# A change to a kernel

A Trainium2 kernel in raw Bass. Each change is traced through the code before it is run; then its result is given, and at the end why.

## The inputs

The reference program's inputs, by name, type and shape:

~~~text
L0_attn_x: float32 [8, 512, 128]
L0_attn_w_qkv: float32 [128, 384]
L0_attn_w_out: float32 [128, 128]
L0_ffn_router_w: float32 [7, 128]
L0_ffn_w_gate: float32 [7, 128, 512]
L0_ffn_w_up: float32 [7, 128, 512]
L0_ffn_w_down: float32 [7, 512, 128]
L0_ffn_sw_gate: float32 [1, 128, 512]
L0_ffn_sw_up: float32 [1, 128, 512]
L0_ffn_sw_down: float32 [1, 512, 128]
L1_attn_W_qkv: float32 [384, 128]
L1_attn_W_out: float32 [128, 128]
L1_ffn_gate_W: float32 [128, 8]
L1_ffn_gate_b: float32 [8]
L1_ffn_W1: float32 [8, 128, 256]
L1_ffn_b1: float32 [8, 256]
L1_ffn_W2: float32 [8, 256, 128]
L1_ffn_b2: float32 [8, 128]
L1_ffn_ln_gamma: float32 [128]
L1_ffn_ln_beta: float32 [128]
~~~

## The kernel

This version passes the check below. Parts that the changes do not touch are left out, as marked.

~~~python
import struct
from contextlib import ExitStack
import concourse.bass as bass
from concourse import mybir
F32 = mybir.dt.float32
BF16 = mybir.dt.bfloat16
U32 = mybir.dt.uint32
I32 = mybir.dt.int32
ALU = mybir.AluOpType
ACT = mybir.ActivationFunctionType
AX = mybir.AxisListType
P = 128
D = 128
S = 512
B = 8
# ... lines 16 to 19 left out
NG = H // HG
# ... lines 21 to 138 left out
def attention(nc, X, const, w, scratch, causal, due=None, gate=None, routed=None):
    L = "c" if causal else "w"
# ... lines 141 to 143 left out
    R = 2 if causal else NT + 1
# ... lines 145 to 147 left out
    LATE = (0, 3) if causal else (2, 2, 2, 0)
# ... lines 149 to 152 left out
    NE = 2 * HG if causal else 10
    VC = 0 if causal else KC
    with nc.cleanup_on_exit(), ExitStack() as ctx:
        def sb(name, shape, dt=F32):
            return ctx.enter_context(nc.sbuf_tensor(L + name, shape, dt))
        def sem(name):
            return nc.alloc_semaphore(name=L + name)
        QS = sb("qs", [P, H, S], BF16)
        KS = sb("ks", [P, H, S], BF16)
        E = routed.E if causal else sb("e", [P, NE, 2 * S])
# ... lines 163 to 178 left out
        if not causal:
            M = sb("m", [P, 2, HG, NT, NT * DIL])
            MD = sb("md", [P, HG, NT, NT * DIL])
        NM = sb("nm", [P, 2, SHIFTS * HG, NT]) if causal else sb("nm", [P, SHIFTS * HG, NT])
# ... lines 183 to 196 left out
        BOTH = sb("both", [P, 2, S])
        ON = BOTH[:, 0, :].rearrange("p (t d) -> p t d", t=NT)
        OT = BOTH[:, 1, :]
        NONES = 2 * NG if causal else 1
        ST = ctx.enter_context(nc.psum_tensor(L + "st", [P, 2, 2 * S], F32))
        SM = ctx.enter_context(nc.psum_tensor(L + "sm", [P, 2, S], F32))
        OA = ctx.enter_context(nc.psum_tensor(L + "oa", [P, S], F32))
        MI = ctx.enter_context(nc.psum_tensor(L + "mi", [P, S], F32))
# ... lines 205 to 214 left out
        s_xt = sem("xt")
# ... lines 216 to 226 left out
        s_st = sem("st")
# ... lines 228 to 246 left out
        if causal:
            WG, WU, WD, XB, WS, YS, SOURCE, s_in = (routed.WG, routed.WU, routed.WD, routed.XB, routed.WS, routed.YS, routed.SOURCE,
# ... lines 249 to 251 left out
            UP = ST[:, :, :].rearrange("p i (w f) -> p i w f", w=2)
            TX, Y = OA[:, 0:P], MI[:, 0:D]
            s_out = [sem(f"out{q}") for q in range(RING0)]
            s_tx, s_rx, s_up, s_sg, s_h, s_y, s_ys = (sem(n) for n in ("stx", "srx", "sup", "ssg", "sh", "sy", "sys"))
            s_wg, s_wu = sem("swg"), sem("swu")
            def word(eng, at):
                return eng.value_load(routed.TAB[0:1, at:at + 1], min_val=0, max_val=(1 << 18) - 1)
            def expert(word, place):
                return (word >> (EBITS * (place + 2))) & (TOP - 1)
# ... lines 261 to 266 left out
        if gate:
# ... lines 268 to 275 left out
            s_gw = sem("gw")
# ... lines 277 to 296 left out
            marks = {}
# ... lines 298 to 305 left out
        def loaded(b):
            return 16 * (2 * SPLIT * (b + 1) + (0 if causal else b))
# ... lines 308 to 408 left out
        SEQ = {"block", "pow", "cast", "ones", "marks", "fill", "results", "early", "norm_stats", "norm_rows", "xT", "proj", "rot", "join", "part1", "left1", "part2", "left2",
# ... lines 410 to 451 left out
        def walk(eng, handlers):
            turn = -1
            for e in order:
                turn += e[0] in BANK
                if e[0] == "ready" and eng is nc.tensor:
# ... lines 457 to 461 left out
                    eng.wait_ge(s_ones, NONES)
# ... lines 463 to 465 left out
                if e[0] in BANK and eng is nc.tensor and turn and not own:
                    eng.wait_ge(*emptied(turn - 1))
                of = (e[1],) if e[0] in SEQ else (e[1], e[1] % NG, e[1] // NG)
# ... lines 469 to 481 left out
        def _(dve):
            def norm_stats(b, turn):
                if not due and b == 0:
                    dve.wait_ge(s_x, 16)
                if not due and b == 1:
                    dve.wait_ge(const["late"], 16 * LATER)
# ... lines 488 to 497 left out
            def norm_rows(b, turn):
# ... lines 499 to 502 left out
                if b:
                    dve.wait_ge(s_xt, b)
# ... lines 505 to 537 left out
            def smax(n, g, b, turn, j):
                hs, t = j // NT, j % NT
                dve.wait_ge(s_sm, SMU * n + j + 1)
                if causal:
# ... lines 542 to 545 left out
                    dve.tensor_reduce(NM[:, n % 2, first:first + heads, t], got, AX.X, ALU.max).then_inc(s_mx, 1)
# ... lines 547 to 552 left out
            def maxima(n, g, b, turn):
# ... lines 554 to 558 left out
                flat = M[:, n % 2, :, :, :].rearrange("p h t k -> p (h t) k")
# ... lines 560 to 566 left out
                dve.tensor_reduce(NM[:, NT * HG:(NT + 1) * HG, :], own, AX.X, ALU.max, negate=True).then_inc(s_mp, 1)
# ... lines 568 to 633 left out
            def routed_block(i, turn):
                if i + 1 < BLOCKS0:
# ... lines 636 to 639 left out
                    if j > 1:
                        dve.wait_ge(s_up, j - 1)
                    dve.tensor_copy(WS[:, j % 2, 1, :], WU[:, bass.ds(e * F0, F0)]).then_inc(s_wu, 1)
                if 0 <= i < BLOCKS0:
                    dve.wait_ge(s_sg, i + 1)
                    dve.tensor_tensor(SG[:, i % 2, :], SG[:, i % 2, :], UP[:, i % 2, 1, :], ALU.mult).then_inc(s_h, 1)
                if i > 0:
                    j = i - 1
                    dve.wait_ge(s_y, j + 1)
# ... lines 649 to 740 left out
        def _(pe):
# ... lines 742 to 760 left out
            def proj(b, turn, side):
                if not due and b == 0 and side == 0:
                    pe.wait_ge(s_w, 32)
                pe.wait_ge(s_xt, b + 1)
# ... lines 765 to 768 left out
            def rot(b, turn, side):
                pe.wait_ge(s_xt, b + 1)
# ... lines 771 to 773 left out
            def turn_rows(i):
# ... lines 775 to 777 left out
                pe.transpose(TX, XB[:, i % QUEUE0, 0:D], const["ident"]).then_inc(s_tx, 1)
            loaded_words = {}
            def routed_block(i, turn):
# ... lines 781 to 784 left out
                if 0 <= i < BLOCKS0:
                    pe.wait_ge(s_rx, i + 1)
                    if i > 1:
                        pe.wait_ge(s_h, i - 1)
# ... lines 789 to 793 left out
                    m.then_inc(s_up, 1)
                if i > 0:
                    j = i - 1
                    e = expert(loaded_words["now"], i % UN - 1)
                    pe.wait_ge(s_h, j + 1)
# ... lines 799 to 803 left out
                    m.then_inc(s_y, 1)
            def values(b, turn, which):
                pe.wait_ge(s_xt, b + 1)
# ... lines 807 to 813 left out
            def smax(n, g, b, turn, j):
                if j == 0:
                    pe.wait_ge(s_rd[g], loaded(b))
# ... lines 817 to 941 left out
            def g_count(q, turn):
                pe.wait_ge(s_r, marks["chosen", q])
# ... lines 944 to 948 left out
        def _(act):
# ... lines 950 to 953 left out
            def norm_rows(b, turn):
                if causal and b >= 2:
                    act.wait_ge(s_shift, b - 1)
                    act.wait_ge(s_xt, b)
# ... lines 958 to 985 left out
            def routed_block(i, turn):
                if i + 1 < BLOCKS0:
# ... lines 988 to 991 left out
                    if j > 1:
                        act.wait_ge(s_up, j - 1)
                    act.copy(WS[:, j % 2, 0, :], WG[:, bass.ds(e * F0, F0)]).then_inc(s_wg, 1)
                    act.wait_ge(s_tx, j + 1)
                    act.copy(RX[:, j % 2, :], TX).then_inc(s_rx, 1)
                if 0 <= i < BLOCKS0:
                    act.wait_ge(s_up, i + 1)
                    if i > 1:
                        act.wait_ge(s_y, i - 1)
                    act.activation(SG[:, i % 2, :], UP[:, i % 2, 0, :], ACT.Silu).then_inc(s_sg, 1)
# ... lines 1002 to 1047 left out
            def g_rows(b, turn):
                act.wait_ge(s_gsh, b + 1)
                room(act, b)
                for t in range(NT):
                    m = act.activation(ROWS[:, b % RING1 * NT + t, 0:D], X[:, b * NT + t, :], ACT.Identity,
                                       bias=gsh[:, b % 2, t:t + 1], scale=grs[:, b % 2, t:t + 1])
                m.then_inc(s_grow, 1)
                act.activation(ROWS[:, rows_of(b), IN_TOKEN].bitcast(U32), const["steps"][:, b * NT:(b + 1) * NT], ACT.Identity,
                               bias=const["row"]).then_inc(s_gtok, 1)
# ... lines 1057 to 1059 left out
            def g_soft(q, turn, part):
                if part == 0:
                    T = NT * (GROUPS[q][1] - GROUPS[q][0])
                    act.wait_ge(s_r, marks["less", q])
                    act.activation(route.V[:, 0:T, :], route.V[:, 0:T, :], ACT.Exp).then_inc(s_gex, 1)
            def finish(b, turn):
                act.wait_ge(s_r, marks["padded"])
                for e in range(1, NE1, 2):
                    at = act.value_load(route.PAD[0:1, 0, e:e + 1], min_val=0, max_val=TOP * CAP - P)
                    act.dma_start(gate.rounds[0][bass.ds(at, P)], gate.ZE[:, 0:IN_ROW]).then_inc(s_pad, 16)
            def g_put(q, turn):
                act.wait_ge(s_r, marks["chosen", q])
# ... lines 1072 to 1079 left out
        def _(pool):
# ... lines 1081 to 1118 left out
            def maxima(n, g, b, turn):
# ... lines 1120 to 1129 left out
                blocks = NM[:, 0:NT * HG, :].rearrange("p (w h) t -> p w (h t)", w=NT)
# ... lines 1131 to 1133 left out
                pool.tensor_tensor(LW[:, :, :], DIF[:, g, :].rearrange("p (a k) -> p a k", a=1).broadcast_to(wide),
                                   const["own"].rearrange("p (w a) -> p w a", a=1).broadcast_to(wide), ALU.mult).then_inc(s_mw, 1)
# ... lines 1136 to 1149 left out
            def fill(b, turn):
# ... lines 1151 to 1155 left out
                for val, c in layouts:
                    pool.memset(val[:, :, :, c + DH:c + OC], float(KINDS)).then_inc(s_init, 1)
            def ones(b, turn, which, g=0):
                if causal:
                    stack, value = (KS, MINUS_ONES) if which else (QS, 0.0)
                    words = stack[:, g * HG:(g + 1) * HG, :].rearrange("p h s -> p (h s)").bitcast(F32)
                    pool.memset(words, value).then_inc(s_ones, 1)
# ... lines 1163 to 1208 left out
            def loads(part, turn):
                if part == 0:
# ... lines 1211 to 1215 left out
                    pool.memset(gate.B2[:, :, :], 0.0).then_inc(s_gb2, 1)
# ... lines 1217 to 1232 left out
            def g_put(q, turn):
                pool.wait_ge(s_r, marks["placed", q])
# ... lines 1235 to 1251 left out
        def _(sp):
# ... lines 1253 to 1255 left out
            def parts_out(b, turn, side):
                if b:
                    sp.wait_ge(s_pt[side], NPT * (b + 1))
                if side == 0 and b >= 2:
                    for g in range(NG):
                        sp.wait_ge(s_rd[g], loaded(b - 2))
# ... lines 1262 to 1287 left out
            def routed_block(i, turn):
                if i > 0:
                    j = i - 1
                    sp.wait_ge(s_ys, j + 1)
                    sp.dma_start(routed.results[j * P:(j + 1) * P], YS[:, j % RING0, :]).then_inc(s_out[j % RING0], 16)
            def ones(b, turn, which, g=0):
# ... lines 1294 to 1297 left out
                ones_ = const["ones_b"][0:SPLIT, :].rearrange("p (a k) -> p a k", a=1).broadcast_to([SPLIT, H * S // P, P])
# ... lines 1299 to 1302 left out
                    sp.wait_ge(s_st, U * (n - NG + 1))
                sp.dma_start(QS[MR0:MR1, g * HG:(g + 1) * HG, :], MR[:, :]).then_inc(s_ml, 16)
                if not causal:
                    sp.dma_start(QS[DR0:DR0 + SPLIT, g * HG:(g + 1) * HG, :], MR[NT * SPLIT * HG:MROWS, :]).then_inc(s_ml, 16)
            def loads(part, turn):
                if part == 0:
                    sp.dma_start(gate.GW[:, :], gate.gate_w).then_inc(s_gload, 16)
# ... lines 1310 to 1317 stand in the diff
                    sp.wait_ge(s_gz, 3)
                    sp.dma_start(gate.rounds[0][SPARE * P:(SPARE + 1) * P], gate.ZE[:, 0:IN_ROW]).then_inc(s_gw, 16)
                    sp.dma_start(gate.rounds[1][SPARE * P:(SPARE + 1) * P], gate.ZE[:, :]).then_inc(s_gw, 16)
                if part == 2:
                    for side in range(2):
                        sp.wait_ge(s_pt[side], NPT * B)
                    sp.dma_start(gate.W2[:, :, :, :], gate.w2.rearrange("e (c h) d -> h e c d", h=P)).then_inc(s_gw, 16)
            def finish(b, turn):
                sp.wait_ge(s_r, marks["padded"])
                for e in range(0, NE1, 2):
                    at = sp.value_load(route.PAD[0:1, 0, e:e + 1], min_val=0, max_val=TOP * CAP - P)
                    sp.dma_start(gate.rounds[0][bass.ds(at, P)], gate.ZE[:, 0:IN_ROW]).then_inc(s_pad, 16)
                sp.wait_ge(s_gw, 16 * 7)
                for i in range(RING1):
                    sp.wait_ge(s_sc[i], 16 * NT * len(range(i, B, RING1)))
                sp.wait_ge(s_pad, 16 * NE1)
            walk(sp, dict(block=routed_block, parts_out=parts_out, ones=ones, stacks=stacks, rows=rows, loads=loads, finish=finish))
def constants():
# ... lines 1336 to 1340 left out
    marks = np.zeros((P, NT), np.float32)
    for i in range(SPLIT):
        marks[MR0 + i:MR0 + NT * SPLIT:SPLIT] = np.eye(NT)
    parts = {
# ... lines 1345 to 1350 left out
        "marks": marks,
# ... lines 1352 to 1361 left out
        "powers": np.tile(8.0 ** np.arange(6, dtype=np.float32), (P, 1)),
# ... lines 1363 to 1366 left out
    at, n = {}, 0
    for name, a in parts.items():
        at[name] = (n, n + a.shape[1])
        n += a.shape[1]
    return np.concatenate([a.astype(np.float32) for a in parts.values()], axis=1), at
def setup(nc, ctx, c_dram, at, x_dram, X, w0qkv, w0out, w1qkv, w1out, w1rot, s_late):
    def sb(name, shape, dt=F32):
        return ctx.enter_context(nc.sbuf_tensor(name, shape, dt))
    const = {}
    C = sb("const", [P, c_dram.shape[1]])
# ... lines 1377 to 1380 left out
    W1 = sb("w1t", [P, 3 * D])
# ... lines 1382 to 1388 left out
    def others(sp):
# ... lines 1390 to 1393 left out
        sp.dma_start(W1[:, :], w1qkv).then_inc(s_late, 16)
# ... lines 1395 to 1403 left out
    return const, {"qkv": W0, "out": WO0}, {"qkv": W1[:, :], "rot": WR1[:, :], "out": WO1[:, :]}
# ... lines 1405 to 1407 left out
NX0 = NE0 + 1
HB0 = F0 // P
NE1 = 8
F1 = 256
HB1 = F1 // P
ROUNDS = 2
BOOST = 0.5
TOP = 8
# ... lines 1416 to 1422 left out
BLOCKS1 = 40
USED1 = 39
LATER = 11
SOON1 = 4
# ... lines 1427 to 1429 left out
ROWS_PLAN = (("g_norm", 10), ("g_shift", 12), ("g_rows", 13), ("g_turn", 14), ("g_logits", 15), ("g_beta", 19))
PAIR_PLAN = ((("g_soft", 21, 0), ("g_soft", 22, 1), ("g_soft", 24, 2), ("g_soft", 27, 3), ("g_soft", 28, 4), ("g_soft", 30, 5), ("g_count", 33), ("g_place", 34), ("g_put", 37)), (39, 43, 47, 48, 48, 50, 53, 55))
SINGLE_PLAN = ((("g_soft", 20, 0), ("g_soft", 21, 1), ("g_soft", 22, 2), ("g_soft", 23, 3), ("g_soft", 25, 4), ("g_soft", 25, 5), ("g_count", 27), ("g_place", 26), ("g_put", 28)), (29, 30, 31, 31))
LOADS_PLAN = (36, 68, 228)
OUT_W = D
OUT_ROW = D + 1
# ... lines 1436 to 1441 stand in the diff
Z0 = IN_ROW
MID_ROW = Z0 + D
TT = B * NT
CAP = B * S + P
UN = 4
EBITS = 3
RBITS = 9
SPARE = TOP * CAP // P
ROWS1 = P << RBITS
NOWHERE = 1 << 17
class Steps:
    def __init__(self, eng, sem):
        self.eng, self.sem, self.n = eng, sem, 0
    def wait(self):
        if self.n:
            self.eng.wait_ge(self.sem, self.n)
# ... lines 1458 to 1464 left out
def across(x, shape):
    return x.rearrange("p (a e) -> p a e", a=1).broadcast_to(shape)
class Routing:
    def __init__(self, nc, ctx, name, const, experts, together, blocks, tiles):
        def sb(n, shape, dt=F32):
            return ctx.enter_context(nc.sbuf_tensor(name + n, shape, dt))
        self.const, self.E, self.together, self.N, self.T = const, experts, together, blocks, tiles
        self.sets = 1 if together else 2
        self.V = sb("V", [P, tiles, TOP])
        self.EQ = sb("EQ", [P, tiles, TOP])
        self.BEST = sb("BEST", [P, 2, tiles])
        self.LOW = sb("LOW", [P, tiles])
        self.HOT = sb("HOT", [P, 2, tiles, TOP])
        self.HB = sb("HB", [P, self.sets, tiles, TOP], BF16)
        self.AT = sb("AT", [P, tiles, TOP])
        self.DEST = sb("DEST", [P, 2, tiles])
        self.IDX = sb("IDX", [P, 2, tiles], U32)
        self.PAD = sb("PAD", [P, self.sets, TOP], U32)
        self.CNT = sb("CNT", [P, TOP])
        self.GT = sb("GT", [P, TOP, TT])
        self.NB = sb("NB", [P, TOP])
        self.SQ = sb("SQ", [P, TOP, TOP])
        self.END = sb("END", [P, TOP])
        self.BEG = sb("BEG", [P, TOP])
        self.K = sb("K", [P, TOP])
# ... lines 1490 to 1501 stand in the diff
        for j in range(2):
            best = self.BEST[:, j, lo:hi]
            st(dve.tensor_reduce, best, V, AX.X, ALU.max)
            st(dve.tensor_tensor, EQ, V, best.rearrange("p (t a) -> p t a", a=1).broadcast_to(wide), ALU.is_equal)
            st(dve.tensor_tensor, EQ, EQ, across(self.const["column_less"], wide), ALU.mult)
            st(dve.tensor_reduce, LOW, EQ, AX.X, ALU.min)
            n = st(dve.tensor_tensor, HOT[:, j], EQ, LOW.rearrange("p (t a) -> p t a", a=1).broadcast_to(wide),
# ... lines 1509 to 1513 left out
        if self.together:
            yield st(dve.tensor_tensor, self.HB[:, 0, lo:hi, :], HOT[:, 0], HOT[:, 1], ALU.add)
        else:
            yield st(dve.tensor_copy, self.HB[:, :, lo:hi, :], HOT)
    def count(self, pe, PO, sem, lo, hi):
        for i in range(self.sets):
            T = PO.shape[2] - 1
            pe.matmul(PO[:, i, lo:hi, :], self.const["before_b"], self.HB[:, i, lo:hi, :], start=(lo == 0 and i == 0),
                      stop=False, skip_group_check=True)
            for t in range(lo, hi):
                m = pe.matmul(PO[:, i, t + 1:T + 1, :], self.const["ones_b"],
                              self.HB[:, i, t:t + 1, :].broadcast_to([P, T - t, TOP]), start=False,
                              stop=(t == T - 1), skip_group_check=True)
        m.then_inc(sem, 1)
    def place(self, st, dve, PO, lo, hi, bases):
        wide = [P, hi - lo, TOP]
        AT, EQ = self.AT[:, lo:hi, :], self.EQ[:, lo:hi, :]
        for j in range(2):
            if j < self.sets:
                st(dve.tensor_tensor, AT, PO[:, j, lo:hi, :], across(bases[j], wide), ALU.add)
            st(dve.tensor_tensor, EQ, AT, self.HOT[:, j, lo:hi, :], ALU.mult)
            st(dve.tensor_reduce, self.DEST[:, j, lo:hi], EQ, AX.X, ALU.add)
        return st(dve.tensor_copy, self.IDX[:, :, lo:hi], self.DEST[:, :, lo:hi])
    def table(self, st, dve, i, total):
        E, N, const = self.E, self.N, self.const
        st(dve.tensor_copy, self.CNT[:, :], total)
        st(dve.tensor_tensor, self.GT[:, :, :], self.CNT[:, :].rearrange("p (e a) -> p e a", a=1).broadcast_to(
            [P, TOP, TT]), across(const["steps"], [P, TOP, TT]), ALU.is_gt)
        st(dve.tensor_reduce, self.NB[:, :], self.GT[:, :, :], AX.X, ALU.add)
        st(dve.tensor_tensor, self.SQ[:, :, :], across(self.NB[:, :], [P, TOP, TOP]),
           const["upto"].rearrange("p (a e) -> p a e", a=TOP), ALU.mult)
        st(dve.tensor_reduce, self.END[:, :], self.SQ[:, :, :], AX.X, ALU.add)
        st(dve.tensor_tensor, self.BEG[:, :], self.END[:, :], self.NB[:, :], ALU.subtract)
        yield
        st(dve.tensor_tensor, self.K[:, :], const["base_block"], self.BEG[:, :], ALU.subtract)
        shape = [P, N, E]
        block = const["block"][:, 0:N].rearrange("p (j a) -> p j a", a=1).broadcast_to(shape)
        GE, ON, RJ = (x[:, :, 0:E] for x in (self.GE, self.ON, self.RJ))
        st(dve.tensor_tensor, GE, block, across(self.END[:, 0:E], shape), ALU.is_ge)
        yield
        st(dve.tensor_tensor, ON, block, across(self.BEG[:, 0:E], shape), ALU.is_ge)
        st(dve.tensor_tensor, ON, ON, GE, ALU.subtract)
        yield
# ... lines 1557 to 1576 stand in the diff
        def sb(name, shape, dt=F32):
# ... lines 1578 to 1590 stand in the diff
        self.YS = const["w0"][:, :].rearrange("p (q d) -> p q d", d=D)
        self.s_in = [nc.alloc_semaphore(name=f"ain{q}") for q in range(QUEUE0)]
def route_and_share(nc, X, const, routed, SLOT, rows_dram, router, gate, up, down, sgate, sup, sdown):
    WG = routed.WG.rearrange("p (e f) -> p e f", e=NX0)
    WU = routed.WU.rearrange("p (e f) -> p e f", e=NX0)
    WD = routed.WD.rearrange("p (e c d) -> p e c d", e=NX0, c=HB0)
    SOURCE, XB, s_in = routed.SOURCE, routed.XB, routed.s_in
    with nc.cleanup_on_exit(), ExitStack() as ctx:
        def sb(name, shape, dt=F32):
            return ctx.enter_context(nc.sbuf_tensor("a" + name, shape, dt))
        def sem(name):
            return nc.alloc_semaphore(name="a" + name)
        def ps(name, shape):
            return ctx.enter_context(nc.psum_tensor("a" + name, shape, F32))
        route = Routing(nc, ctx, "a", const, NE0, True, BLOCKS0, TT)
        RT = sb("rt", [P, NE0])
        ROWS = sb("rows", [P, 2, TT, OUT_ROW])
        XT = sb("xT", [P, B * S])
# ... lines 1609 to 1611 left out
        WHICH = sb("which", [P, 2, TT], U32)
# ... lines 1613 to 1618 left out
        HB = sb("hb", [P, RING, BLOCKS0])
# ... lines 1620 to 1624 left out
        HT = sb("ht", [P, 3, S])
        G = ps("g", [P, 2, S])
        U = ps("u", [P, 2, S])
        Y = ps("y", [P, NT * D])
        TP = ps("tp", [P, S])
        RB = ps("rb", [P, S])
        INV = RB[:, TT * TOP:TT * TOP + BLOCKS0]
        RB = RB[:, 0:TT * TOP].rearrange("p (t e) -> p t e", e=TOP)
# ... lines 1633 to 1646 left out
        s_xt = sem("xt")
# ... lines 1648 to 1651 left out
        s_words = sem("words")
# ... lines 1653 to 1658 left out
        s_h = sem("h")
        s_y = sem("y")
        s_c = sem("c")
        K, SH = HB0, NE0
        TH = TT // 2
        marks = {}
# ... lines 1665 to 1744 left out
        def _(dve):
# ... lines 1746 to 1784 left out
            def ranks():
                both = [P, 2 * TT, TOP]
                def flat(x):
                    return x[:, :, :].rearrange("p j t -> p (j t)")
# ... lines 1789 to 1804 left out
            def slots():
                both = [P, 2 * TT, TOP]
# ... lines 1807 to 1812 left out
            def owners():
                shape = [P, BLOCKS0, TOP]
# ... lines 1815 to 1826 left out
            def words():
                W = BLOCKS0 // UN + 1
                st(dve.memset, route.EJ[:, :], 0.0)
                st.wait()
                dve.wait_ge(s_words, 1)
                st(dve.tensor_copy, route.EJ[:, 2:2 + BLOCKS0], WORDS)
                st(dve.tensor_tensor, route.WE[:, :, :], bass.AP(route.EJ, 0, [[BLOCKS0 + 2 * UN, P], [UN, W], [1, UN + 2]]),
                   const["powers"].rearrange("p (a d) -> p a d", a=1).broadcast_to([P, W, UN + 2]), ALU.mult)
                st(dve.tensor_reduce, route.WF[:, 0:W], route.WE[:, :, :], AX.X, ALU.add)
                st(dve.tensor_copy, routed.TAB[:, :], route.WF[:, 0:W])
# ... lines 1837 to 1843 left out
            def hidden(n):
                dve.wait_ge(s_sg, n + 1)
                if n > 2:
                    dve.wait_ge(s_y, n - 2)
                dve.tensor_tensor(HT[:, n % 3, :], SG[:, n % 2, :], U[:, n % 2, :], ALU.mult).then_inc(s_h, 1)
            def add(b):
                now = X[:, b * NT:(b + 1) * NT, :].rearrange("p t d -> p (t d)")
                dve.wait_ge(s_y, K * (b + 1))
                dve.wait_ge(s_xn, b + 1)
                dve.tensor_tensor(now, now, Y[:, :], ALU.add).then_inc(s_c, 1)
# ... lines 1854 to 1859 left out
        def _(sp):
            sp.dma_start(WG[:, SH, :], sgate[0]).then_inc(s_shared[0], 16)
            sp.dma_start(RT[:, :], router).then_inc(s_rw, 16)
            sp.dma_start(WU[:, SH, :], sup[0]).then_inc(s_shared[1], 16)
            sp.dma_start(WD[:, SH, :, :], sdown[0].rearrange("(c h) d -> h c d", h=P)).then_inc(s_shared[2], 16)
            for dst, routed in ((WG, gate), (WU, up)):
                sp.dma_start(dst[:, 0:NE0, :], routed.rearrange("e d h -> d e h")).then_inc(s_w, 16)
            for e in range(NE0):
                sp.dma_start(WD[:, e, :, :], down[e].rearrange("(c h) d -> h c d", h=P)).then_inc(s_w, 16)
            def place(h):
                sp.wait_ge(s_xn, (h + 1) * B // 2)
                sp.wait_ge(s_r, marks["weighed", h])
# ... lines 1872 to 1879 left out
        def _(pe):
            for _ in range(WARM0):
                pe.matmul(G[:, 0, :], const["ident"], const["cos"], start=True, stop=True)
            def turn(b):
                pe.wait_ge(s_xt0, b + 1)
                if b:
                    pe.wait_ge(s_xt, b)
# ... lines 1887 to 1889 left out
            def logits(b):
                if b == 0:
                    pe.wait_ge(s_rw, 16)
                else:
                    pe.wait_ge(s_r, marks["taken", b - 1])
                pe.wait_ge(s_xt, b + 1)
# ... lines 1896 to 1899 left out
            def count(h):
                pe.wait_ge(s_r, marks["chosen", h])
                route.count(pe, PO, s_po, h * TH, (h + 1) * TH)
            def gate_(n):
                b, k = divmod(n, K)
                if k == 0:
                    pe.wait_ge(s_xt, b + 1)
                if n > 1:
                    pe.wait_ge(s_h, n - 1)
# ... lines 1909 to 1914 left out
            def down_(n):
                b, k = divmod(n, K)
                pe.wait_ge(s_h, n + 1)
# ... lines 1918 to 1924 left out
                m.then_inc(s_y, 1)
# ... lines 1926 to 1931 left out
            def owners():
                pe.wait_ge(s_r, marks["owners"])
# ... lines 1934 to 1937 left out
        def _(act):
            def rows(b, j):
                act.wait_ge(s_sh, b + 1)
                for t in range(NT):
                    m = act.activation(ROWS[:, j, b * NT + t, 0:D], X[:, b * NT + t, :], ACT.Identity,
                                       bias=shift[:, b, t:t + 1], scale=rstd[:, b, t:t + 1])
                m.then_inc((s_xt0, s_xn)[j], 1)
            def turn(b):
                act.wait_ge(s_tp, b + 1)
                act.copy(XT[:, b * S:(b + 1) * S], TP[:, :]).then_inc(s_xt, 1)
            def weights_(h):
                w = W12[:, 1, half(h)]
                act.wait_ge(s_r, marks["apart", h])
                act.activation(w, w, ACT.Tanh, scale=0.5).then_inc(s_e, 1)
            def gate_(n):
                act.wait_ge(s_gu, n + 1)
                if n > 1:
                    act.wait_ge(s_h, n - 1)
# ... lines 1956 to 1960 left out
        def _(pool):
# ... lines 1962 to 1967 left out
            def invert(i):
                if i == 0:
                    pool.wait_ge(s_r, marks["slots"])
# ... lines 1971 to 1979 left out
            for q in range(FIRST0):
                pool.indirect_dma_start(XB[:, q, :], None, rows_dram,
                                        bass.IndirectOffsetOnAxis(ap=SOURCE[:, q:q + 1], axis=0)).then_inc(s_in[q], 16)
class Gate:
    def __init__(self, nc, ctx, const, routed, rounds, gate_w, gate_b, w1, b1, w2, b2, gamma, beta):
        def sb(name, shape, dt=F32):
            return ctx.enter_context(nc.sbuf_tensor("b" + name, shape, dt))
# ... lines 1987 to 1996 stand in the diff
        self.GB = sb("gb", [P, NE1])
        self.ROWS = routed.ROWS[:, :].rearrange("p (t n) -> p t n", n=IN_ROW)
        self.ZE = sb("ze", [P, MID_ROW])
        self.BASE = sb("base", [P, 2, 2, TOP])
        self.COUNT = sb("count", [P, 2, TOP])
        self.AT = sb("at", [P, 2, 2 * NT, TOP])
# ... lines 2003 to 2015 stand in the diff
        Q = QUEUE1
        def sb(n, shape):
            return ctx.enter_context(nc.sbuf_tensor(name + n, shape, F32))
        def sem(n):
            return nc.alloc_semaphore(name=name + n)
# ... lines 2021 to 2027 stand in the diff
        self.s_tx, self.s_xt, self.s_ws, self.s_up, self.s_y, self.s_z = (
            sem(n) for n in ("stx", "sxt", "sws", "sup", "sy", "sz"))
        self.s_h = [sem(f"sh{c}") for c in range(HB1)]
def expert_passes(nc, const, gate, goals):
# ... lines 2032 to 2040 stand in the diff
            return ctx.enter_context(nc.sbuf_tensor("b" + name, shape, dt))
        def sem(name):
            return nc.alloc_semaphore(name="b" + name)
        def ps(name, shape):
            return ctx.enter_context(nc.psum_tensor("b" + name, shape, F32))
        both = [Pass(nc, ctx, r) for r in range(ROUNDS)]
        R = sb("r", [P, Q, MID_ROW])
        stats = sb("stats", [P, 4, 6])
        mv = sb("mv", [P, K, 2])
        std = sb("std", [P, K])
        rstd = sb("rstd", [P, K])
        eps = sb("eps", [P, 1])
        root = sb("root", [P, 1])
        UP = ps("up", [P, 2, HB, S])
        TX = ps("tx", [P, 2, S])
        Y = ps("y", [P, 2, S])
        s_bo, s_pad, s_tab = sem("sbo"), sem("spad"), sem("stab")
        s_bn, s_mv, s_sd, s_rs, s_u, s_o, s_eps, s_root = (
# ... lines 2059 to 2093 stand in the diff
                        q = j % Q
                        x = R[:, q, 0:D]
                        y = Y[:, j % 2, 0:D]
                        dve.wait_ge(p.s_y, j + 1)
                        dve.scalar_tensor_tensor(z0(q), y, R[:, q, IN_W0:IN_W0 + 1], x, ALU.mult, ALU.add
                                                 ).then_inc(p.s_z, 1)
                        dve.scalar_tensor_tensor(x, y, BOOST, x, ALU.mult, ALU.add).then_inc(s_bo, 1)
                marks["table"] = st.n
            def second(p):
                for i in range(1, N + 2):
                    if i - 1 < N:
                        j = i - 1
                        q = j % Q
                        dve.wait_ge(p.s_y, j + 1)
                        dve.scalar_tensor_tensor(z0(q), Y[:, j % 2, 0:D], R[:, q, IN_W1:IN_W1 + 1], z0(q), ALU.mult,
                                                 ALU.add).then_inc(p.s_z, 1)
                    if i > 1:
                        j = i - 2
                        dve.wait_ge(s_mv, j + 1)
                        dve.scalar_tensor_tensor(z0(j % Q), z0(j % Q), mv[:, j % K, 0:1], GA[:, :], ALU.subtract,
                                                 ALU.mult).then_inc(s_u, 1)
                    if i - 1 < N:
                        j = i - 1
                        dve.wait_ge(p.s_z, j + 1)
                        dve.bn_stats(stats[:, j % 4, :], z0(j % Q)).then_inc(s_bn, 1)
                    if i > 1:
                        j = i - 2
                        dve.wait_ge(s_sd, j + 1)
                        dve.reciprocal(rstd[:, j % K:j % K + 1], std[:, j % K:j % K + 1]).then_inc(s_rs, 1)
                    if i - 1 < N:
                        j = i - 1
                        dve.wait_ge(s_bn, j + 1)
                        dve.bn_aggr(mv[:, j % K, :], stats[:, j % 4, :]).then_inc(s_mv, 1)
# ... lines 2127 to 2133 stand in the diff
            dve.memset(eps[:, :], EPS).then_inc(s_eps, 1)
            first(both[0])
            second(both[1])
        @block.sync
        def _(sp):
# ... lines 2139 to 2155 stand in the diff
                        sp.dma_start(rows[1][bass.ds(at, P)], gate.ZE[:, :]).then_inc(s_pad, 16)
            for p in both:
                loads(p)
            for q in range(Q):
                sp.wait_ge(both[1].s_out[q], 16 * len(range(q, N, Q)))
        @block.tensor
        def _(pe):
# ... lines 2163 to 2189 stand in the diff
                        for c in range(HB):
                            pe.wait_ge(p.s_h[c], j + 1)
                            m = pe.matmul(Y[:, j % 2, 0:D], p.HT[:, j % 2, c, :], W2[:, bass.ds(e * HB * D + c * D, D)],
                                          start=False, stop=(c == HB - 1))
                        m.then_inc(p.s_y, 1)
            for p in both:
                products(p)
# ... lines 2197 to 2211 stand in the diff
                        act.wait_ge(p.s_tx, j + 1)
# ... lines 2213 to 2228 stand in the diff
                middle(p)
        @block.gpsimd
        def _(pool):
            for p in both:
                to = IN_TOKEN if p.r else IN_NEXT
                for i in range(N):
                    q = i % Q
# ... lines 2236 to 2242 stand in the diff
                                            bounds_check=B * S - 1 if p.r else ROWS1 - 1, oob_is_err=False
                                            ).then_inc(p.s_out[q], 16)
def build(nc, c, x, w0qkv, w0out, router, gate, up, down, sgate, sup, sdown, w1qkv, w1out, gate_w, gate_b, w1, b1, w2, b2,
          gamma, beta, w1rot, out):
    at = constants()[1]
    with ExitStack() as ctx:
        X = ctx.enter_context(nc.sbuf_tensor("X", [P, B * NT, D], F32))
        s_late = nc.alloc_semaphore(name="late")
        const, attn0, attn1 = setup(nc, ctx, c, at, x, X, w0qkv, w0out, w1qkv, w1out, w1rot, s_late)
        parts = nc.dram_tensor("qk_parts", [2, 2, COPIES[1] * DH, H, S], BF16).ap()
        attention(nc, X, const, attn0, parts, False)
        rows = nc.dram_tensor("rows_0", [2 * B * S, OUT_ROW], F32).ap()
        results = nc.dram_tensor("results_0", [BLOCKS0 * P, D], F32).ap()
        slots = ctx.enter_context(nc.sbuf_tensor("slots", [P, 2, TT], U32))
        rounds = [nc.dram_tensor(f"rows_{i + 1}", [ROWS1, n], F32).ap() for i, n in enumerate((IN_ROW, MID_ROW))]
        routed = Routed(nc, ctx, const, rows, results)
        route_and_share(nc, X, const, routed, slots, rows, router, gate, up, down, sgate, sup, sdown)
        second = Gate(nc, ctx, const, routed, rounds, gate_w, gate_b, w1, b1, w2, b2, gamma, beta)
        attention(nc, X, const, attn1, parts, True, (slots, results), second, routed)
# ... lines 2262 to 2266 left out
def kernel(**inputs):
# ... lines 2268 to 2279 left out
    arrays["L1_ffn_b1"] = np.ascontiguousarray(arrays["L1_ffn_b1"].reshape(NE1 * HB1, P).T)
    args = [nc.dram_tensor(name, a.shape, mybir.dt.from_np(a.dtype), kind="ExternalInput").ap()
# ... lines 2282 to 2286 left out
~~~

## The check

Each version is built for the chip and then run in the instruction-level simulator with its race detector on. The run must end, and the outputs must be finite and agree with the reference within bounds. A version can fail by a data race, a semaphore race, a deadlock, NaN or inf, wrong values, a read of memory that it has not written, or a refusal by the build. The simulator fills memory that was never written with NaN and refuses most reads of bytes that still belong to an earlier tile.

## Change 1, to the kernel above

~~~diff
--- before.py
+++ after.py
@@ -1310,8 +1310,8 @@
                     sp.dma_start(gate.GB[:, :], gate.gate_b.partition_broadcast(P)).then_inc(s_gload, 16)
                     sp.dma_start(gate.BE[:, :], gate.beta.partition_broadcast(P)).then_inc(s_gbeta, 16)
                 if part == 1:
-                    sp.dma_start(gate.W1[:, :, :], gate.w1.rearrange("e d h -> d e h")).then_inc(s_gw, 16)
-                    sp.dma_start(gate.B1[:, :, :], gate.b1.rearrange("h (e c) -> h e c", c=HB1)).then_inc(s_gw, 16)
+                    sp.dma_start(gate.W1[:, :, 0:F1], gate.w1.rearrange("e d h -> d e h")).then_inc(s_gw, 16)
+                    sp.dma_start(gate.W1[:, :, F1:FW], gate.b1.rearrange("h (e c) -> h e c", c=HB1)).then_inc(s_gw, 16)
                     sp.wait_ge(s_gb2, 1)
                     sp.dma_start(gate.B2[0:1, :, :], gate.b2.rearrange("(a e) d -> a e d", a=1)).then_inc(s_gw, 16)
                     sp.dma_start(gate.GA[:, :], gate.gamma.partition_broadcast(P)).then_inc(s_gw, 16)
@@ -1436,6 +1436,8 @@
 RING = 8
 FARBITS = 13
 FAR = 1 << FARBITS
+FW = F1 + HB1
+LOADED = 8
 IN_XB = D
 IN_TOKEN, IN_W0, IN_W1, IN_NEXT = range(2 * D, 2 * D + 4)
 IN_ROW = 2 * D + 4
@@ -1490,12 +1492,15 @@
         self.GE = sb("GE", [P, blocks, TOP])
         self.ON = sb("ON", [P, blocks, TOP])
         self.RJ = sb("RJ", [P, blocks, TOP])
-        self.EJ = sb("EJ", [P, blocks + 2 * UN])
-        self.RB = sb("RB", [P, blocks])
-        words = blocks // UN + 1
-        self.WE = sb("WE", [P, words, UN + 2])
-        self.WF = sb("WF", [P, words + blocks // 2])
-        self.TAB = sb("TAB", [P, self.sets, words + blocks // 2], I32)
+        if together:
+            self.EJ = sb("EJ", [P, blocks + 2 * UN])
+            self.RB = sb("RB", [P, blocks])
+            words = blocks // UN + 1
+            self.WE = sb("WE", [P, words, UN + 2])
+            self.WF = sb("WF", [P, words])
+        else:
+            self.ER = sb("ER", [P, 2, blocks])
+            self.TAB = sb("TAB", [P, 2, 2, blocks], I32)
     def choose(self, st, dve, lo, hi):
         wide = [P, hi - lo, TOP]
         V, EQ, LOW, HOT = self.V[:, lo:hi, :], self.EQ[:, lo:hi, :], self.LOW[:, lo:hi], self.HOT[:, :, lo:hi, :]
@@ -1557,20 +1562,13 @@
         st(dve.tensor_tensor, RJ, block, across(self.K[:, 0:E], shape), ALU.add)
         st(dve.tensor_tensor, RJ, RJ, ON, ALU.mult)
         yield
-        st(dve.memset, self.EJ[:, :], 0.0)
-        st(dve.tensor_reduce, self.EJ[:, 2:2 + N], GE, AX.X, ALU.add)
-        st(dve.tensor_scalar, self.EJ[:, :], self.EJ[:, :], float(TOP - 1), None, ALU.min)
-        st(dve.tensor_reduce, self.RB[:, :], RJ, AX.X, ALU.add)
-        st(dve.scalar_tensor_tensor, self.RB[:, :], GE[:, :, E - 1], float(SPARE), self.RB[:, :], ALU.mult, ALU.add)
+        EJ, RB = self.ER[:, 0, :], self.ER[:, 1, :]
+        st(dve.tensor_reduce, EJ, GE, AX.X, ALU.add)
+        st(dve.tensor_scalar, EJ, EJ, float(TOP - 1), None, ALU.min)
         yield
-        W = N // UN + 1
-        st(dve.tensor_tensor, self.WE[:, :, :], bass.AP(self.EJ, 0, [[N + 2 * UN, P], [UN, W], [1, UN + 2]]),
-           const["powers"].rearrange("p (a d) -> p a d", a=1).broadcast_to([P, W, UN + 2]), ALU.mult)
-        st(dve.tensor_reduce, self.WF[:, 0:W], self.WE[:, :, :], AX.X, ALU.add)
-        pairs = self.RB[:, :].rearrange("p (j two) -> p j two", two=2)
-        st(dve.scalar_tensor_tensor, self.WF[:, W:], pairs[:, :, 1], float(1 << RBITS), pairs[:, :, 0], ALU.mult,
-           ALU.add)
-        n = st(dve.tensor_copy, self.TAB[:, i, :], self.WF[:, :])
+        st(dve.tensor_reduce, RB, RJ, AX.X, ALU.add)
+        st(dve.scalar_tensor_tensor, RB, GE[:, :, E - 1], float(SPARE), RB, ALU.mult, ALU.add)
+        n = st(dve.tensor_copy, self.TAB[:, i, :, :], self.ER[:, :, :])
         yield n
 class Routed:
     def __init__(self, nc, ctx, const, rows, results):
@@ -1578,13 +1576,13 @@
             return ctx.enter_context(nc.sbuf_tensor("a" + name, shape, dt))
         self.rows, self.results = rows, results
         self.E = sb("e", [P, 2 * HG, 2 * S])
-        self.LATE = sb("late", [P, NX0 * HB0 * D])
+        self.LATE = sb("late", [P, NX0 * HB0 * D + NE1 * HB1])
         self.ROWS = sb("ring", [P, RING1 * NT * IN_ROW])
         self.SOURCE = sb("source", [P, BLOCKS0], U32)
         self.TAB = sb("tab", [P, BLOCKS0 // UN + 1], I32)
         flat = self.E[:, :, :].rearrange("p e n -> p (e n)")
         self.WG, self.WU = flat[:, 0:NX0 * F0], flat[:, NX0 * F0:2 * NX0 * F0]
-        self.WD = self.LATE[:, :]
+        self.WD = self.LATE[:, 0:NX0 * HB0 * D]
         at = QUEUE0 * OUT_ROW
         self.XB = self.ROWS[:, 0:at].rearrange("p (q n) -> p q n", n=OUT_ROW)
         self.WS = self.ROWS[:, at:at + 4 * F0].rearrange("p (i w f) -> p i w f", i=2, w=2)
@@ -1987,10 +1985,9 @@
         self.rounds, self.gate_w, self.gate_b, self.w1, self.b1, self.w2, self.b2, self.gamma, self.beta = (
             rounds, gate_w, gate_b, w1, b1, w2, b2, gamma, beta)
         self.LATE = routed.LATE
-        self.W1 = routed.LATE[:, 0:NE1 * F1].rearrange("p (e f) -> p e f", e=NE1)
+        self.W1 = routed.LATE[:, 0:NE1 * FW].rearrange("p (e f) -> p e f", e=NE1)
         self.W2 = sb("w2", [P, NE1, HB1, D])
-        self.B1 = sb("b1", [P, NE1, HB1])
-        self.B2 = routed.LATE[:, NE1 * F1:NE1 * (F1 + D)].rearrange("p (e d) -> p e d", e=NE1)
+        self.B2 = routed.LATE[:, NE1 * FW:NE1 * (FW + D)].rearrange("p (e d) -> p e d", e=NE1)
         self.GA = sb("ga", [P, D])
         self.BE = sb("be", [P, D])
         self.GW = sb("gw", [P, NE1])
@@ -2003,13 +2000,13 @@
         self.EQ = sb("eq", [P, 2, 2 * NT, TOP])
         self.route = Routing(nc, ctx, "b", const, NE1, False, BLOCKS1, 2 * NT)
     def sums(self):
-        return self.LATE[:, NE1 * (F1 + D):NE1 * (F1 + 2 * D)].rearrange("p (i s) -> p i s", i=2)
+        return self.LATE[:, NE1 * (FW + D):NE1 * (FW + 2 * D)].rearrange("p (i s) -> p i s", i=2)
     def early(self):
         both = self.W2[:, :, :, :].rearrange("p e c d -> p (e c d)").rearrange("p (k s n) -> p k s n", k=2, s=2)
         return both[:, 0], both[:, 1]
     def flat(self):
         return (self.W1[:, :, :].rearrange("p e f -> p (e f)"), self.W2[:, :, :, :].rearrange("p e c d -> p (e c d)"),
-                self.B1[:, :, :].rearrange("p e c -> p (e c)"), self.B2[:, :, :].rearrange("p e d -> p (e d)"))
+                self.B2[:, :, :].rearrange("p e d -> p (e d)"))
 class Pass:
     def __init__(self, nc, ctx, r):
         name = f"b{r}"
@@ -2021,7 +2018,7 @@
         self.r = r
         self.width = MID_ROW if r else IN_ROW
         self.XT = sb("xt", [P, 2, P])
-        self.WS = sb("ws", [P, 2, F1])
+        self.WS = sb("ws", [P, 2, FW])
         self.HT = sb("ht", [P, 2, HB1, P])
         self.s_in = [sem(f"in{q}") for q in range(Q)]
         self.s_out = [sem(f"ot{q}") for q in range(Q)]
@@ -2032,9 +2029,8 @@
     N = USED1
     Q = QUEUE1
     K = 8
-    F = F1
     HB = HB1
-    W1, W2, B1, B2 = gate.flat()
+    W1, W2, B2 = gate.flat()
     GA, rows = gate.GA, gate.rounds
     with nc.cleanup_on_exit(), ExitStack() as ctx:
         def sb(name, shape, dt=F32):
@@ -2059,35 +2055,27 @@
             sem(n) for n in ("sbn", "smv", "ssd", "srs", "su", "so", "seps", "sroot"))
         marks = {}
         block = ctx.enter_context(nc.Block())
-        def word(eng, r, at):
-            return eng.value_load(gate.route.TAB[0:1, r, at:at + 1], min_val=0, max_val=(1 << 18) - 1)
-        def words(eng, r):
-            if r:
-                eng.wait_ge(s_tab, marks["table"])
-            return [word(eng, r, at) for at in range(SOON1)]
-        def more(eng, r, known):
-            if len(known) * UN < N:
-                known.append(word(eng, r, len(known)))
-        def expert(known, i):
-            return (known[i // UN] >> (EBITS * (i % UN + 2))) & (TOP - 1)
+        def loaded(engine, r, k, i, below):
+            return nc.values_load_multi_w_load_instructions(
+                gate.route.TAB[0:1, r, k, i:min(i + LOADED, N)], engines=[engine], min_val=0, max_val=below - 1,
+                skip_runtime_bounds_check_because="the table is a sum of one-hot terms over experts and regions, clamped"
+            )[1]
+        def experts(engine, r, i):
+            return loaded(engine, r, 0, i, NE1)
         def z0(q):
             return R[:, q, Z0:Z0 + D]
-        def bias(known, i, c):
-            return B1[:, bass.ds(expert(known, i) * HB + c, 1)]
+        def bias(p, i, c):
+            return p.WS[:, i % 2, F1 + c:F1 + c + 1]
         @block.vector
         def _(dve):
             def first(p):
-                known = words(dve, 0)
                 st = Steps(dve, s_tab)
                 later = gate.route.table(st, dve, 1, gate.COUNT[:, 1, :])
                 for i in range(N + 1):
-                    more(dve, 0, known)
                     next(later, None)
                     if i < N:
                         dve.wait_ge(p.s_up, i + 1)
-                        if i > 1:
-                            dve.wait_ge(p.s_y, i - 1)
-                        dve.tensor_scalar(p.HT[:, i % 2, 0, :], UP[:, i % 2, 0, 0:P], bias(known, i, 0), 0.0, ALU.add,
+                        dve.tensor_scalar(p.HT[:, i % 2, 0, :], UP[:, i % 2, 0, 0:P], bias(p, i, 0), 0.0, ALU.add,
                                           ALU.max).then_inc(p.s_h[0], 1)
                     if i > 0:
                         j = i - 1
@@ -2127,7 +2115,6 @@
                     if i > 1:
                         j = i - 2
                         q = j % Q
-                        dve.wait_ge(s_u, j + 1)
                         dve.wait_ge(s_rs, j + 1)
                         dve.scalar_tensor_tensor(z0(q), z0(q), rstd[:, j % K:j % K + 1], R[:, q, IN_XB:IN_XB + D],
                                                  ALU.mult, ALU.add).then_inc(s_o, 1)
@@ -2139,17 +2126,17 @@
             def loads(p):
                 for i in range(N):
                     q = i % Q
-                    if i % 2 == 0:
+                    if i % LOADED == 0:
                         if i == 0 and p.r:
                             sp.wait_ge(s_tab, marks["table"])
-                        pair = word(sp, p.r, BLOCKS1 // UN + 1 + i // 2)
+                        regions = loaded(mybir.EngineType.SP, p.r, 1, i, 1 << RBITS)
                     if i == 0 and p.r:
                         sp.wait_ge(s_pad, 16 * NE1)
                         for k in range(Q):
                             sp.wait_ge(both[0].s_out[k], 16 * len(range(k, N, Q)))
                     if i >= Q:
                         sp.wait_ge(p.s_out[q], 16 * (i // Q))
-                    at = ((pair >> (RBITS * (i % 2))) & ((1 << RBITS) - 1)) * P
+                    at = regions[i % LOADED] * P
                     sp.dma_start(R[:, q, 0:p.width], rows[p.r][bass.ds(at, P)]).then_inc(p.s_in[q], 16)
                     if p.r == 0 and i % 4 == 3 and i // 4 < NE1:
                         at = sp.value_load(gate.route.PAD[0:1, 1, i // 4:i // 4 + 1], min_val=0, max_val=TOP * CAP - P)
@@ -2163,27 +2150,24 @@
             def products(p):
                 def turn_rows(i):
                     pe.wait_ge(p.s_in[i % Q], 16 * (i // Q) + 16)
-                    if i > 1:
-                        pe.wait_ge(p.s_xt, i - 1)
                     pe.transpose(TX[:, i % 2, 0:P], R[:, i % Q, 0:D], const["ident"]).then_inc(p.s_tx, 1)
-                known = words(pe, p.r)
+                if p.r:
+                    pe.wait_ge(s_tab, marks["table"])
                 turn_rows(0)
                 for i in range(N + 1):
-                    more(pe, p.r, known)
                     if i + 1 < N:
                         turn_rows(i + 1)
                     if i < N:
-                        pe.wait_ge(p.s_ws, i + 1)
                         pe.wait_ge(p.s_xt, i + 1)
                         for c in range(HB):
-                            if i > 1:
-                                pe.wait_ge(p.s_h[c], i - 1)
                             m = pe.matmul(UP[:, i % 2, c, 0:P], p.WS[:, i % 2, c * P:(c + 1) * P], p.XT[:, i % 2, :],
                                           start=True, stop=True)
                         m.then_inc(p.s_up, 1)
                     if i > 0:
                         j = i - 1
-                        e = expert(known, j)
+                        if j % LOADED == 0:
+                            known = experts(mybir.EngineType.PE, p.r, j)
+                        e = known[j % LOADED]
                         if j > 1:
                             pe.wait_ge(p.s_z if p.r else s_bo, j - 1)
                         pe.matmul(Y[:, j % 2, 0:D], const["ones"], B2[:, bass.ds(e * D, D)], start=True, stop=False)
@@ -2197,15 +2181,14 @@
         @block.scalar
         def _(act):
             def middle(p):
-                known = words(act, p.r)
+                if p.r:
+                    act.wait_ge(s_tab, marks["table"])
                 for i in range(-1, N + 2):
-                    more(act, p.r, known)
                     if i + 1 < N:
                         j = i + 1
-                        e = expert(known, j)
-                        if j > 1:
-                            act.wait_ge(p.s_up, j - 1)
-                        act.copy(p.WS[:, j % 2, :], W1[:, bass.ds(e * F, F)]).then_inc(p.s_ws, 1)
+                        if j % LOADED == 0:
+                            known = experts(mybir.EngineType.Activation, p.r, j)
+                        act.copy(p.WS[:, j % 2, :], W1[:, bass.ds(known[j % LOADED] * FW, FW)])
                         if j == 0 and p.r:
                             act.wait_ge(s_eps, 1)
                             act.activation(root[:, :], eps[:, :], ACT.Sqrt, bias=eps[:, :]).then_inc(s_root, 1)
@@ -2213,16 +2196,12 @@
                         act.copy(p.XT[:, j % 2, :], TX[:, j % 2, 0:P]).then_inc(p.s_xt, 1)
                     if 0 <= i < N:
                         act.wait_ge(p.s_up, i + 1)
-                        if i > 1:
-                            act.wait_ge(p.s_y, i - 1)
                         for c in range(0 if p.r else 1, HB):
-                            act.activation(p.HT[:, i % 2, c, :], UP[:, i % 2, c, 0:P], ACT.Relu, bias=bias(known, i, c)
+                            act.activation(p.HT[:, i % 2, c, :], UP[:, i % 2, c, 0:P], ACT.Relu, bias=bias(p, i, c)
                                            ).then_inc(p.s_h[c], 1)
                     if p.r and 0 <= i - 2 < N:
                         j = i - 2
                         act.wait_ge(s_mv, j + 1)
-                        if j >= K:
-                            act.wait_ge(s_o, j - K + 1)
                         act.activation(std[:, j % K:j % K + 1], mv[:, j % K, 1:2], ACT.Sqrt, bias=eps[:, :]
                                        ).then_inc(s_sd, 1)
             for p in both:
@@ -2236,7 +2215,6 @@
                     if p.r:
                         pool.wait_ge(s_o, i + 1)
                     else:
-                        pool.wait_ge(p.s_z, i + 1)
                         pool.wait_ge(s_bo, i + 1)
                     at = bass.IndirectOffsetOnAxis(ap=R[:, q, to:to + 1].bitcast(U32), axis=0)
                     pool.indirect_dma_start(goals[p.r], at, z0(q) if p.r else R[:, q, :], None,
~~~

### Trace

1. Hunks in order.
 - Loads: `gate.W1[:, :, 0:F1]` and `gate.W1[:, :, F1:FW]` are filled by two DMAs. The bias goes into W1's last columns, and the `s_gw` count is unchanged.
 - Constants: `FW = F1 + HB1` = 258, `LOADED = 8`.
 - `Routing`: EJ, RB, WE and WF exist only when `together`; otherwise ER and TAB `[P, 2, 2, blocks]`.
 - `table`: writes unpacked experts and regions through ER into TAB.
 - `Routed.LATE` grows by `NE1 * HB1` = 16 columns; WD is sliced.
 - `Gate`: W1, B2 and `sums` move; B1 goes.
 - `Pass.WS` becomes `[P, 2, FW]`.
 - `expert_passes`: word decoding becomes `loaded`/`experts`; `bias` reads `p.WS`.
 - Removed waits: DVE `s_y` and `s_u`; PE `s_xt`, `s_ws`, `s_h`; ACT `s_up`, `s_y`, `s_o`; Pool `s_z`.

2. Load DMAs. The destinations are `[P, 8, 256]` and `[P, 8, 2]`, and each source is rearranged to the same shape. They cover disjoint columns of each 258-wide row. The increments stay at one each, so `sp.wait_ge(s_gw, 16 * 7)` still counts seven. This closes.

3. LATE layout. W1 takes 8·258 = 2064 columns, B2 the next 1024, sums the next 1024, ending at 4112. The old end was 8·512 = 4096, and LATE gained exactly 16 columns. The old end fitted in the old LATE, so the new one fits. `WD = self.LATE[:, 0:NX0 * HB0 * D]` keeps its size. Growth is 64 bytes for LATE and a few hundred elsewhere, offset by removed tensors; no total can be formed from what is printed.

4. Table. `EJ, RB = self.ER[:, 0, :], self.ER[:, 1, :]`, each `[P, 40]`. Both are written by reductions before `tensor_copy` into `self.TAB[:, i, :, :]`, shape `[P, 2, 40]` on both sides. Experts are clamped to 7. Regions are at most SPARE = 8·(4096+128)/128 = 264, below the 512 bound. ER is reused for i = 1 in a later Block than i = 0, each time by chained DVE steps. The body of `Steps.__call__` is left out. The together router uses EJ, WE, WF and `routed.TAB` in its own `words`, and its `if together` branch supplies the first three. This closes.

5. Index loads. `experts` is reloaded at j = 0, 8, 16, 24, 32; the last covers 32..38, seven values, with `known[38 % 8]` = index 6. Pass 1 readers wait on `marks["table"]` first; SP does so at i = 0. The loader's helper is not printed beyond its call, so register pressure cannot be judged here.

6. PE waits removed.
 - `turn_rows(i)` overwrites `TX[:, i%2]`, read by ACT for i-2. It runs in PE trip i-1, after trip i-2 passed `pe.wait_ge(p.s_xt, i+1)`, i.e. value i-1. For i = 2 that is trip 0 with value 1. Closed.
 - `UP[:, i%2, c]` is overwritten at trip i; trip i-1 computed Y(i-2) after `pe.wait_ge(p.s_h[c], j + 1)` with j = i-2. Those readers have finished. Closed.
 - `s_ws`: ACT issues the WS copy before the XT copy that raises `s_xt`. The Trainium skill's tensor engine page calls ACT strict FIFO, so `s_xt >= i+1` follows the WS copy.

7. HT reuse. DVE writes `HT[:, i%2, 0]`, read by Y(i-2). In trip i-1 DVE already executed `dve.wait_ge(p.s_y, j + 1)` with j = i-2, so value i-1 is met. ACT writes c = 1 after `s_up >= i+1`; up(i) is issued after Y(i-2), and the Trainium skill's tensor engine page states that matmuls complete in program order. Closed.

8. Other removed waits.
 - DVE `s_u`: the next wait, `s_rs`, comes from a reciprocal issued later on the same FIFO engine than the `s_u` write, so it covers that write.
 - ACT `s_o`: `std[:, j%8]` is last read by reciprocal(j-8), issued on DVE before `bn_aggr(j)`, and ACT waits `s_mv >= j+1`.
 - Pool `s_z`: `s_bo` is raised by the immediately following DVE operation.
 These rest on the same FIFO ordering.

9. WS reuse, first by PE. ACT writes `p.WS[:, j % 2, :]` in trip i = j-1. PE read that slot in up(j-2). ACT trip j-2 passed `act.wait_ge(p.s_up, i + 1)`, value j-1. So PE's reads are done even without the removed line. For j = 2: trip 0 waited for `s_up >= 1`, which up(0) raises.

10. WS has a second reader now. `bias(p, i, c)` returns `p.WS[:, i % 2, F1 + c:F1 + c + 1]`. In pass 0 DVE uses it: `dve.tensor_scalar(p.HT[:, i % 2, 0, :], UP[:, i % 2, 0, 0:P], bias(p, i, 0), ...)`. Formerly that pointer was into B1, which nothing rewrote during the pass. Does anything hold ACT's WS copy for j = 2 until DVE has read slot 0 column 256 for i = 0?
 - ACT trip -1: WS(0), XT(0). Trip 0: WS(1), wait `s_tx >= 2`, XT(1), wait `s_up >= 1`, the relu for c = 1. Trip 1: WS(2), writing all 258 columns of slot 0, before its `s_tx` wait.
 - DVE trip 0: a table step, wait `s_up >= 1`, then `tensor_scalar` reading slot 0 column 256, raising `s_h[0]` to 1.
 - Both sides hang on the same `s_up >= 1`; ACT waits on no DVE semaphore here.

11. Could it be closed through PE? `s_h[0]` is awaited by PE only for Y(0), in trip 1, after turn_rows(2) and up(1). The latest PE signals ACT has taken before WS(2) are transpose 1 and up(0), both earlier than Y(0). So no chain closes it.

12. A middle trip, j = 10: ACT has `s_up >= 9`, `s_tx >= 10`. Up(8) was issued after Y(6), which implies `s_h[0] >= 7`, so DVE is known only through read 6. The write to slot 0 needs read 8. The last, j = 38, has read 36 open the same way. The removed `act.wait_ge(p.s_y, i - 1)` at i = 8 gave `s_y >= 7`, also only read 6. In pass 1 ACT reads both biases itself, so only pass 0 is exposed.

13. Weighing: the removed waits are covered by neighbours, the layout adds up, and the counts are kept. The fault is the bias moved into the double-buffered WS: ACT's copy of block j and DVE's scalar read of block j-2 share column F1 with no order, from j = 2 of pass 0. If the overwrite wins, another expert's bias is used, but a race detector should report the unordered pair first. The forecast is a data race.

Verdict before the run: it fails with a data race (chance of passing: 5 in 100).

### Result

The version failed with a data race.

~~~text
RaceCondition: Single-core race (core 0)
WRITE(b0ws) without proper synchronization with prior op READ(b0ws) which is DVE instruction #2328, but this WRITE is only synchronized with DVE instructions through #2320.
Prior Instruction I-26998 : DVE TensorScalarPtr wait:S[b0sup]>=1 out=[dt.float32@b0ht_set:[[512, 128], [1, 128]]] in=[dt.float32@bup_set:[[2048, 128], [1, 128]], dt.float32@b0ws_set+256:[[516, 128], [1, 1]], 0] op0=AluOpType.add reverse0=False op1=AluOpType.max reverse1=False apply_transpose=False is_tensor_scalar_addr=False is_scalar_tensor_tensor=False is_tensor_tensor_scan=False negate_second_output=False  update:S[b0sh0]++1
Current Instruction I-31366 : ACT TensorCopy out=[dt.float32@b0ws_set:[[516, 128], [1, 258]]] in=[dt.float32@alate_set:R[Activation_tmp_31371][[4112, 128], [1, 258]]] 
~~~

## Trying a fix

Step 10 found it: DVE #2328, with `S[b0sup]>=1`, reads `b0ws_set+256` for block 0, while ACT's 258-column copy for j = 2 is ordered only through #2320. ACT must wait for that read, which `s_h[0]` counts; restoring `s_y` or `s_up` would not supply it.

~~~diff
--- before.py
+++ after.py
@@ -2189,4 +2189,6 @@
                         if j % LOADED == 0:
                             known = experts(mybir.EngineType.Activation, p.r, j)
+                        if j > 1:
+                            act.wait_ge(p.s_h[0], j - 1)
                         act.copy(p.WS[:, j % 2, :], W1[:, bass.ds(known[j % LOADED] * FW, FW)])
                         if j == 0 and p.r:
~~~

`s_h[0] >= j - 1` means that the bias read of block j-2 has ended, so the copy follows it. The read needs up(j-2), which needs only ACT's earlier copies, so no cycle forms. In pass 1 ACT raises the count itself, one trip earlier. No space or counts change. The remaining risk is a fault hidden behind the race, in the other removed waits or in pass 1's index loads; it looks small. Chance of passing: 88 in 100.

The patched version failed with a data race.

~~~text
RaceCondition: Single-core race (core 0)
WRITE(b0ws) without proper synchronization with prior op READ(b0ws) which is Activation instruction #1287, but this WRITE is only synchronized with Activation instructions through #1284.
Prior Instruction I-31365 : ACT Activation wait:S[b0sup]>=1 out=[dt.float32@b0ht_set+128:[[512, 128], [1, 128]]] in=[dt.float32@bup_set+512:[[2048, 128], [1, 128]], dt.float32@b0ws_set+257:[[516, 128], [1, 1]], 1, 0] func=ActivationFunctionType.Relu  update:S[b0sh1]++1
Current Instruction I-31367 : ACT TensorCopy out=[dt.float32@b0ws_set:[[516, 128], [1, 258]]] in=[dt.float32@alate_set:R[Activation_tmp_31372][[4112, 128], [1, 258]]] 
~~~

### A second try, on top of the first

The first try's cause was right but its patch fell short: the DVE pair is gone, and the other reader of the bias columns now shows. The message names Activation #1287, the relu for c = 1 in trip 0, waiting `S[b0sup]>=1` and reading `b0ws_set+257`. ACT's own copy for j = 2 then overwrites all 258 columns of that slot in trip 1, ordered with ACT only through #1284. So issue order on ACT does not satisfy the check here; the end of the relu has to be awaited, and `s_h[1]` counts it. Pass 1 has the same slip for c = 1, since ACT reads both biases there. Waiting on every `s_h[c]` before the copy covers DVE in pass 0 and ACT in both passes.

~~~diff
--- before.py
+++ after.py
@@ -2190,5 +2190,6 @@
                             known = experts(mybir.EngineType.Activation, p.r, j)
                         if j > 1:
-                            act.wait_ge(p.s_h[0], j - 1)
+                            for c in range(HB):
+                                act.wait_ge(p.s_h[c], j - 1)
                         act.copy(p.WS[:, j % 2, :], W1[:, bass.ds(known[j % LOADED] * FW, FW)])
                         if j == 0 and p.r:
~~~

Each `s_h[c]` has one producer per pass and rises once a block, so count j-1 means that every bias read of block j-2 has ended. ACT issued its relu for j-2 in the trip before, so waiting on its own count cannot deadlock. No tensor or increment changes. Another same-engine pair behind removed waits could still show, but those left, such as z0 behind `s_rs`, wait on a later increment of that engine. Chance of passing: 88 in 100.

The patched version passed the check.

The run confirms that both waits together satisfy the check; it was not run on a chip. The patch cures the race and keeps the bias in `WS`, giving up ACT's freedom to refill a slot before block j-2's relus end. The first try's "needs only ACT's earlier copies" is false: up(j-2) also follows Y(j-4), which awaits ACT's relu. One `act.wait_ge(p.s_y, j - 1)` before the copy should also serve, since Y(j-2) follows both biased reads of block j-2; this was not run.

## Why change 1 failed

The rule comes from the two messages: a compute engine's copy may refill a slot only after the end of every read of it is known to the refilling engine, and a signal that releases a reader does not show that it has read. In the passing kernel nothing rewrote `B1` during the passes, and `s_up` sufficed for `WS` because PE alone read it.

The second fault's rule is that an earlier place in ACT's own queue did not count as the end of the bias read; its completion had to be awaited. This is shown for that pair, not for every pair on one engine.

The Trainium skill's architecture page calls unsynchronised access by independent engines a real hazard, so after the DVE race a chip could use another expert's bias (not run). For the pair on ACT the runs show only what the check demands, not that a chip would misread.

The trace in hindsight. The forecast was right. Steps 10 and 11 decided it for DVE, and step 12's values recount correctly.

Step 12's "so only pass 0 is exposed" does not hold under the check: it takes ACT's own order as enough, and the second run rejects that order for the relu in pass 0. Pass 1 has the same pattern, though no run tested it alone. Step 10's "a second reader" is one short for the same reason: beside PE and DVE, ACT's relu reads column 257 of the slot in pass 0.

Step 3 is false in "a few hundred elsewhere": the new ER and TAB take 960 bytes and the two `WS` grow by 32, against 988 bytes of tensors removed from the second router (the first router's depend on `BLOCKS0`, which is not printed) and 64 of `B1`. Its layout is confirmed: the message prints a row of 4112 for `alate_set`.

Steps 6 and 8 take strict FIFO as completion order. The patched version restores none of the waits they discuss, and the simulator accepted it; a chip was not run. Step 4 leans on the left-out body of `Steps`.

To carry over. When a per-block operand moves from a fixed buffer into a rotating one, list every engine that now reads the slot, the refilling engine included, and check that the refill waits on something that follows each read, not on the signal that merely releases it.
